# Start-up rescheduled: weight-transpose banks, late output-projection preparation, delayed feed-forward weight loads, and shifted statistics and threshold steps

A Trainium2 kernel in raw Bass, reviewed for correctness before it was run.

## The reference

~~~python
import numpy as np
import jax
import jax.numpy as jnp
def _softmax(x, axis=-1):
    return jax.nn.softmax(x, axis=axis)
def _gelu(x):
    return jax.nn.gelu(x, approximate=True)
def _silu(x):
    return jax.nn.silu(x)
def _sigmoid(x):
    return jax.nn.sigmoid(x)
def _layernorm(x, axis=-1, eps=1e-05):
    m = jnp.mean(x, axis=axis, keepdims=True)
    v = jnp.var(x, axis=axis, keepdims=True)
    return (x - m) / jnp.sqrt(v + eps)
def _scatter_add(tgt, idx, src, axis=0):
    return tgt.at[idx].add(src)
def _segment_sum(src, seg, n):
    return jax.ops.segment_sum(src, seg, n)
kernel_name = 'mk_seq_preln_d1_jaxref_r4_fe9ed5'
def setup_inputs(seed: int=0):
    np.random.seed(seed)
    _w = jnp.asarray
    def _L0_attn_setup():
        import jax, jax.numpy as jnp
        import numpy as np
        MODEL_DIM = 256
        NUM_HEADS = 16
        HEAD_DIM = MODEL_DIM // NUM_HEADS
        WINDOW_SIZE = 64
        BATCH = 1
        SEQ_LEN = 1024
        def local_causal_bias(seq_len, window_size, dtype):
            i = jnp.arange(seq_len)[:, None]
            j = jnp.arange(seq_len)[None, :]
            allowed = (j <= i) & (j > i - window_size)
            neg_inf = jnp.array(-jnp.inf, dtype=dtype)
            return jnp.where(allowed, jnp.array(0.0, dtype=dtype), neg_inf)
        key = jax.random.key(seed)
        k_h, k_q, k_k, k_v, k_o = jax.random.split(key, 5)
        s = 1.0 / np.sqrt(MODEL_DIM)
        hidden = jax.random.normal(k_h, (BATCH, SEQ_LEN, MODEL_DIM), dtype=jnp.float32)
        Wq = jax.random.normal(k_q, (MODEL_DIM, MODEL_DIM), dtype=jnp.float32) * s
        Wk = jax.random.normal(k_k, (MODEL_DIM, MODEL_DIM), dtype=jnp.float32) * s
        Wv = jax.random.normal(k_v, (MODEL_DIM, MODEL_DIM), dtype=jnp.float32) * s
        Wo = jax.random.normal(k_o, (MODEL_DIM, MODEL_DIM), dtype=jnp.float32) * s
        return {'hidden': hidden, 'Wq': Wq, 'Wk': Wk, 'Wv': Wv, 'Wo': Wo}
    _L0_attn_in = _L0_attn_setup()
    def _L0_ffn_setup():
        import jax, jax.numpy as jnp
        import numpy as np
        EPS = 1e-05
        def _quantize(W):
            gamma = jnp.mean(jnp.abs(W))
            return jnp.clip(jnp.round(W / (gamma + EPS)), -1.0, 1.0)
        key = jax.random.key(seed)
        k_x, k_w1, k_b1, k_w2, k_b2 = jax.random.split(key, 5)
        n_embd = 256
        d_ff = 4 * n_embd
        B, S = (4, 1024)
        bound1 = 1.0 / np.sqrt(n_embd)
        bound2 = 1.0 / np.sqrt(d_ff)
        x = jax.random.normal(k_x, (B, S, n_embd), dtype=jnp.float32)
        W1 = jax.random.uniform(k_w1, (d_ff, n_embd), jnp.float32, -bound1, bound1)
        b1 = jax.random.uniform(k_b1, (d_ff,), jnp.float32, -bound1, bound1)
        W2 = jax.random.uniform(k_w2, (n_embd, d_ff), jnp.float32, -bound2, bound2)
        b2 = jax.random.uniform(k_b2, (n_embd,), jnp.float32, -bound2, bound2)
        return {'x': x, 'W1': W1, 'b1': b1, 'W2': W2, 'b2': b2}
    _L0_ffn_in = _L0_ffn_setup()
    _d = {'L0_attn_hidden': _L0_attn_in['hidden'], 'L0_attn_Wq': _L0_attn_in['Wq'], 'L0_attn_Wk': _L0_attn_in['Wk'], 'L0_attn_Wv': _L0_attn_in['Wv'], 'L0_attn_Wo': _L0_attn_in['Wo'], 'L0_ffn_W1': _L0_ffn_in['W1'], 'L0_ffn_b1': _L0_ffn_in['b1'], 'L0_ffn_W2': _L0_ffn_in['W2'], 'L0_ffn_b2': _L0_ffn_in['b2']}
    _x0 = _d['L0_attn_hidden']
    _d['L0_attn_hidden'] = jax.random.normal(jax.random.fold_in(jax.random.key(seed), 1), (4, 2048, 256), dtype=_x0.dtype)
    del _x0
    return _d
def reference(L0_attn_hidden, L0_attn_Wq, L0_attn_Wk, L0_attn_Wv, L0_attn_Wo, L0_ffn_W1, L0_ffn_b1, L0_ffn_W2, L0_ffn_b2):
    def _L0_attn_ref(hidden, Wq, Wk, Wv, Wo):
        import jax, jax.numpy as jnp
        import numpy as np
        MODEL_DIM = 256
        NUM_HEADS = 16
        HEAD_DIM = MODEL_DIM // NUM_HEADS
        WINDOW_SIZE = 64
        BATCH = 1
        SEQ_LEN = 1024
        def local_causal_bias(seq_len, window_size, dtype):
            i = jnp.arange(seq_len)[:, None]
            j = jnp.arange(seq_len)[None, :]
            allowed = (j <= i) & (j > i - window_size)
            neg_inf = jnp.array(-jnp.inf, dtype=dtype)
            return jnp.where(allowed, jnp.array(0.0, dtype=dtype), neg_inf)
        B, S, D = hidden.shape
        def proj(x, W):
            y = jnp.einsum('bsd,ed->bse', x, W)
            return y.reshape(B, S, NUM_HEADS, HEAD_DIM).transpose(0, 2, 1, 3)
        q = proj(hidden, Wq)
        k = proj(hidden, Wk)
        v = proj(hidden, Wv)
        scale = 1.0 / np.sqrt(HEAD_DIM)
        bias = local_causal_bias(S, WINDOW_SIZE, hidden.dtype)
        scores = jnp.einsum('bhqd,bhkd->bhqk', q, k) * scale + bias
        attn = jax.nn.softmax(scores, axis=-1)
        out = jnp.einsum('bhqk,bhkd->bhqd', attn, v)
        out = out.transpose(0, 2, 1, 3).reshape(B, S, D)
        return jnp.einsum('bsd,ed->bse', out, Wo)
    def _L0_ffn_ref(x, W1, b1, W2, b2):
        import jax, jax.numpy as jnp
        import numpy as np
        EPS = 1e-05
        def _quantize(W):
            gamma = jnp.mean(jnp.abs(W))
            return jnp.clip(jnp.round(W / (gamma + EPS)), -1.0, 1.0)
        Wq1 = _quantize(W1)
        Wq2 = _quantize(W2)
        h = jax.nn.relu(jnp.einsum('bsd,fd->bsf', x, Wq1) + b1)
        out = jnp.einsum('bsf,df->bsd', h, Wq2) + b2
        return out
    x = L0_attn_hidden
    x = x + _L0_attn_ref(_layernorm(x, axis=-1), L0_attn_Wq, L0_attn_Wk, L0_attn_Wv, L0_attn_Wo)
    x = x + _L0_ffn_ref(_layernorm(x, axis=-1), L0_ffn_W1, L0_ffn_b1, L0_ffn_W2, L0_ffn_b2)
    return x
_drawn_inputs = setup_inputs
def setup_inputs(seed=0):
    import zlib
    import numpy as np
    out = dict(_drawn_inputs(seed))
    spreads = {}
    factors = {'L0_ffn_b1': 22.137, 'L0_ffn_b2': 64.0}
    for name, (base, spread) in spreads.items():
        noise = np.random.default_rng([zlib.crc32(name.encode()), seed]).standard_normal(out[name].shape)
        drawn = base * np.exp(spread * noise) if base else spread * noise
        out[name] = jnp.asarray(drawn.astype(out[name].dtype))
    for name, factor in factors.items():
        out[name] = (out[name] * factor).astype(out[name].dtype)
    return out
~~~

## The kernel before

This version passed the check below.

Parts that the change does not touch are left out, as marked.

~~~python
import concourse.bass as bass
from concourse import mybir
from contextlib import ExitStack
TOK, D, F = 8192, 256, 1024
CH = 512
NCH = TOK // CH
PER_BATCH = 2048 // CH
NQ = NCH * 16
NEG = -1e30
BIG = 61440.0
NX = 6
PARTS = ((0, 0), (1, 0), (0, 1))
WS = 256.0
V_LATE = 11
A_T, A_Q, A_K, A_V = (1, 2), (6, 14), (6, 15), (8, 12)
A_STATS, A_RSTD, A_NORM = (-24, -16), -9, (-9, -8)
N_STATS, N_RSTD, N_NORM = ((-7, 0, 10), (-6, 1, 16)), (-5, 5, 23), ((0, 9, 23), (0, 11, 24))
Q_DMA, K_DMA, V_DMA, A_CARRY = (7, 20), (14, 19), 15, 1
C_WO, C_STATS, C_RSTD, C_NORM = (7, 10), (8, 13), (10, 15), (10, 15)
C_T, C_F, C_Y = (11, 16), (13, 19), (18, 24)
OUT_DMA, X_DMA = (26, 26), 33
X_LATE = (6, 17, 25)
PV_LAG, O_ADD, O_SPLIT0, O_SPLIT1 = 9, 10, 17, 10
ROUNDED = (0, 1, 4, 5, 7, 9, 10, 12, 13, 14, 15)
L_MAX, L_EXP, L_INV, L_NORM, L_TURN, L_PART = 0, 1, 2, 2, 3, 4
NP = 3
V_CLEAR = (16, 18, 22, 26)
W_ABS, W_TERNARY, W_FOLD = (1, 2, 3, 4), (6, 8, 10, 12, 14, 16, 18, 20), (15, 16, 17, 18, 19, 20)
SLOTS = range(-44, NQ + 48)
def rounded(n):
    return n // 16 * (16 - len(ROUNDED)) + sum(q not in ROUNDED for q in range(n % 16 + 1))
def chunk_at(n, pos, first):
    c, r = divmod(n - pos, 16)
    c += first
    return c if r == 0 and 0 <= c < NCH else None
def stage_a(n, pos):
    return chunk_at(n, pos, 1)
def norm_at(n, pos, front):
    c = stage_a(n, pos)
    return 1 + front.index(n) if n in front else c if c == 0 or c and c > len(front) else None
def v_at(n, t):
    c = stage_a(n, A_V[t])
    return c if t else 1 if n == V_LATE else None if c == 1 else c
def spread(n, pos, soonest):
    c = stage_a(n, pos)
    return 0 if n == soonest - 16 else c or None
def stage_c(n, pos):
    return chunk_at(n, pos, -1)
def group_at(n, lag):
    g, r = divmod(n - lag, 4)
    return g if r == 0 and 0 <= g < 4 * NCH else None
def values_at(n, lag):
    return 0 if n == lag + 2 else group_at(n, lag) or None
def _turns():
    pos = {("C", "wo0"): C_WO[0], ("C", "wo1"): C_WO[1]}
    for h in range(2):
        pos["C", f"t{h}"] = C_T[h]
        pos["C", f"y{h}"] = C_Y[h]
        for f in range(4):
            pos["C", f"f{h}{f}"] = C_F[h] + f
    for i, p in enumerate((A_T[0], A_T[1], A_Q[0], A_K[0], A_V[0], A_V[1], A_Q[1], A_K[1])):
        pos["A", i] = p
    order = [(V_LATE if (stage, c, name) == ("A", 1, 4) else 16 * (c + (1 if stage == "C" else -1)) + p, stage == "A", i, stage, c, name)
             for c in range(NCH) for i, ((stage, name), p) in enumerate(pos.items())]
    turn, holder, nxt = {}, {}, 0
    for slot, _, _, stage, c, name in sorted(order):
        nxt = nxt + 1 if slot >= W_FOLD[5] + 2 else (nxt + 1) % 2
        bank = 4 + nxt % 4
        if stage == "A" and c == 0 and 2 <= name < 6:
            bank = name - 2
        turn[stage, c, name] = bank, holder.get(bank)
# ... lines 72 to 75 left out
TURN, USE, SPLIT = _turns()
def build(nc, x_d, wq_d, wk_d, wv_d, wo_d, w1_d, b1_d, w2_d, b2_d, identf_d, maskf_d, smask_d, kmask_d, out_d):
    f32, f16, b16 = mybir.dt.float32, mybir.dt.float16, mybir.dt.bfloat16
    ALU, ACT, AX = mybir.AluOpType, mybir.ActivationFunctionType, mybir.AxisListType
    x_t = x_d.rearrange("b s d -> (b s) d").rearrange("(c t p) d -> c p t d", p=128, t=4)
    out_t = out_d.rearrange("b s d -> (b s) d").rearrange("(c t p) d -> c p t d", p=128, t=4)
    with ExitStack() as ctx:
        def sb(name, shape, dt):
            return ctx.enter_context(nc.sbuf_tensor(name, shape, dt))
        def sem(name):
            return ctx.enter_context(nc.semaphore(name))
# ... lines 87 to 91 left out
        ones = sb("ones", [128, 256], f16)
        wT = {n: [sb(f"w{n}{p}", [128, 2, 256], f16) for p in "hl"] for n in "qkvo"}
        w1T = sb("w1T", [128, 2, F], f16)
        w1L = sb("w1L", [128, F], f16)
# ... lines 96 to 140 left out
        banks = [ctx.enter_context(nc.psum_tensor(f"ps{i}", [128, 512], f32)) for i in range(8)]
        sbank, pvbank, cbank = banks[0:3], banks[3], banks[6:8]
        d_x = [sem(f"d_x{i}") for i in range(NX)]
        d_xb, d_id, d_m, d_b = sem("d_xb"), sem("d_id"), sem("d_m"), sem("d_b")
        d_w = {n: sem(f"d_w{n}") for n in "qkvo12"}
        d_q = [sem(f"d_q{t}") for t in range(2)]
        d_k = [sem(f"d_k{g}") for g in range(4)]
        d_v = [sem(f"d_v{b}") for b in range(3)]
        d_out = [sem(f"d_out{i}") for i in range(2)]
# ... lines 150 to 154 left out
        s_stC, s_agC, s_mvC, s_xnC = sem("s_stC"), sem("s_agC"), sem("s_mvC"), sem("s_xnC")
        s_const, s_wlo, s_fc = sem("s_const"), sem("s_wlo"), sem("s_fc")
        s_xn0 = sem("s_xn0")
        s_gs, s_thr, s_tb, s_td = sem("s_gs"), sem("s_thr"), sem("s_tb"), sem("s_td")
# ... lines 159 to 165 left out
        s_bz, s_bh, s_bias, s_zq, s_zv = sem("s_bz"), sem("s_bh"), sem("s_bias"), sem("s_zq"), sem("s_zv")
        nat = {n: xs[2 + i // 2][:, 2 * (i % 2):2 * (i % 2) + 2, :] for i, n in enumerate("qkvo")}
        n1, n2 = (vb[2][:, 2 * i:2 * i + 2].rearrange("p m a b c d e -> p (m a b c d e)").bitcast(f32) for i in range(2))
        junk = [hT[i // 2][:, 4 * (i % 2):4 * (i % 2) + 4, :].rearrange("p a b -> p (a b)") for i in range(4)]
        n1, n2 = n1.rearrange("p (a b) -> p a b", b=256), n2.rearrange("p (a b) -> p a b", b=1024)
        smask, kmask = pr[0][:, 0:64].bitcast(f16), pr[0][:, 64:112].bitcast(f16)
        below = hT[1][:, 4:8, :].rearrange("p a b -> p (a b)").bitcast(f32)
        def a_bank(c, w):
            return banks[TURN["A", c, w - 8 * c][0]]
        def c_bank(c, name):
            return banks[TURN["C", c, name][0]]
        def place_k(e, c, t, groups=(0, 1)):
            e.wait_ge(s_alo, 8 * c + 4 + 4 * t)
# ... lines 179 to 183 left out
            for g in (2 * t + i for i in groups):
# ... lines 185 to 188 left out
                if t:
                    e.dma_start(ks[g][:, :, :].rearrange("p m n -> p (m n)"),
                                bass.AP(tensor=src, offset=row, ap=[[2 * w, 64], [0, 2], [1, 2 * w]])).then_inc(d_k[g], 16)
                else:
                    e.dma_start(ks[g][:, 0, :], bass.AP(tensor=src, offset=row, ap=[[2 * w, 64], [0, 2], [1, w]])
                                ).then_inc(d_k[g], 16)
                    e.dma_start(bass.AP(tensor=kw[g][:, :, :].tensor, offset=0, ap=[[2 * 1536, 64], [1, 1536]]),
                                bass.AP(tensor=src, offset=row + w, ap=[[2 * w, 64], [32, 16], [1, 96]])).then_inc(d_k[g], 16)
        def place_q(e, c, t, heads=((0, 1, 2, 3), (0, 1, 2, 3), (0, 1, 2, 3))):
            if c >= 1:
                e.wait_ge(s_sc, 16 * (c - 1) + 8 * t + 8)
            else:
                e.wait_ge(s_zq, 1)
            for (to, v), hs in zip(((qbd[t], 0), (qm, 0), (qbd[t], 1)), heads):
                if to is qm and t == 1:
                    continue
                if to is qm and c == 0:
                    e.wait_ge(s_zm, 1)
                e.wait_ge((s_ahi, s_alo)[v], 8 * c + 3 + 4 * t)
                for h in hs:
                    e.dma_start(bass.AP(tensor=to[:, :, :].tensor, offset=(32 * h + v) * 4096 + 32 * h,
                                        ap=[[2 * 4096, 16], [128, 32], [1, 32]]),
                                qst[t][32 * h:32 * h + 32, v, :]).then_inc(d_q[t], 16)
        NQD, NKD = (12, 8), (2, 1)
        block = ctx.enter_context(nc.Block())
        @block.sync
        def _(e):
# ... lines 216 to 225 left out
            def store(c, u):
                e.wait_ge(s_cdv, USE[c, f"y{u}"] + 1)
                e.dma_start(out_t[c][:, 2 * u:2 * u + 2, :], xs[c % NX][:, 2 * u:2 * u + 2, :]).then_inc(d_out[c % 2], 16)
            e.dma_start(xs[0][:, 0:2, :], x_t[0][:, 0:2, :]).then_inc(d_x[0], 16)
            for t in range(2):
                e.dma_start(nat["q"][:, t, :], wq_d[128 * t:128 * t + 128].rearrange("(g r) d -> r g d", g=2)
                            ).then_inc(d_w["q"], 16)
            e.dma_start(identf[:, :], identf_d).then_inc(d_id, 16)
            e.dma_start(smask, smask_d).then_inc(d_s, 16)
            e.dma_start(nat["v"], wv_d.rearrange("(t p) d -> p t d", p=128)).then_inc(d_w["v"], 16)
            e.dma_start(pr[1][:, :], maskf_d).then_inc(d_m, 16)
            e.wait_ge(s_bz, 1)
            for r in (0, 32):
                e.dma_start(bt[r:r + 1, 0:F], b1_d.rearrange("(a n) -> a n", a=1)).then_inc(d_b, 16)
                e.dma_start(bt[r:r + 1, F:], b2_d.rearrange("(a n) -> a n", a=1)).then_inc(d_b, 16)
            e.dma_start(n1, w1_d.rearrange("(t p) d -> p t d", p=128)).then_inc(d_w["1"], 16)
            e.dma_start(n2, w2_d.rearrange("(t p) f -> p t f", p=128)).then_inc(d_w["2"], 16)
            for n in SLOTS:
                for t in range(2):
                    c = spread(n, Q_DMA[t], A_Q[t] + 2)
                    if c is not None:
                        place_q(e, c, t, ((0, 1, 2, 3), (0, 1, 2, 3), (0, 1, 2, 3) if c or t else (2, 3)))
                    c = spread(n, K_DMA[t], A_K[t] + 2)
                    if c is not None:
                        place_k(e, c, t, (0, 1) if c or t else (1,))
                c = spread(n, V_DMA, 17)
                if c is not None:
                    for m in range(4):
                        place_v(c, m)
                for u in range(2):
                    c = stage_c(n, OUT_DMA[u])
                    if c is not None:
                        store(c, u)
            e.wait_ge(d_out[0], 32 * NCH // 2)
            e.wait_ge(d_out[1], 32 * NCH // 2)
        @block.gpsimd
        def _(e):
            def clear_keys_and_queries():
                e.memset(bt[:, :], 0.0).then_inc(s_bz, 1)
                for t in range(2):
                    ins = e.memset(kst[0][t][:, :, 0:64], 0.0)
# ... lines 267 to 274 left out
            def carry(c):
                for t in range(2):
                    e.wait_ge(s_alo, 8 * (c - 1) + 4 + 4 * t)
                    if c >= 2:
                        for g in (2 * t, 2 * t + 1):
                            e.wait_ge(d_k[g], 16 * NKD[g // 2] * (c - 1))
                    e.tensor_copy(kst[c % 2][t][:, :, 0:64], kst[1 - c % 2][t][:, :, CH:]).then_inc(s_car, 1)
            def clear_values(b, m):
# ... lines 283 to 330 left out
            for n in SLOTS:
# ... lines 332 to 343 left out
                for h in range(2):
                    c = stage_c(n, C_RSTD[h])
                    if c is not None:
                        rstd_c(2 * c + h)
                c = norm_at(n, A_RSTD, N_RSTD)
                if c is not None:
                    rstd_a(c)
                c = stage_a(n, A_CARRY)
                if c is not None and c >= 1:
                    carry(c)
                if n in V_CLEAR:
# ... lines 355 to 361 left out
                gg = group_at(n, O_SPLIT0)
                if gg is not None and gg % 4 == 1:
                    o_split(gg // 4)
        @block.scalar
        def _(e):
            def load_x(c):
                e.dma_start(xs[c % NX][:, :, :], x_t[c]).then_inc(d_x[c % NX], 16)
            def mask_keys():
                e.wait_ge(d_km, 16)
                for g in range(2):
                    e.activation(kw[g][:, :, :], kmask.unsqueeze(1).to_broadcast([128, 16, 96]), ACT.Copy).then_inc(s_kw, 1)
            def masks():
                e.wait_ge(d_id, 16)
                e.activation(identb[:, :], identf[:, :], ACT.Copy)
                e.wait_ge(d_m, 16)
                e.activation(maskf[:, :], pr[1][:, :], ACT.Copy).then_inc(s_mask, 1)
            def weights(ws):
                for w in ws:
                    n, t = "qkvo"[w // 2], w % 2
                    e.wait_ge(s_wp, w + 1)
                    e.activation(wT[n][0][:, t, :], banks[4 + w if w < 4 else 6 + w % 2][:, 0:256], ACT.Copy,
                                 scale=WS * (0.25 if n == "q" else 1.0)).then_inc(s_whi, 1)
            def magnitudes(j):
                e.wait_ge(d_w["1" if j < 2 else "2"], 16)
                w = (n1 if j < 2 else n2).rearrange("p a b -> p (a b)")[:, 1024 * (j % 2):1024 * (j % 2) + 1024]
                e.activation(junk[j], w, ACT.Abs, accum_out=gpart[:, j // 2, j % 2:j % 2 + 1]).then_inc(s_abs, 1)
            def fold_w1(j):
                cols = slice(512 * (j % 2), 512 * (j % 2) + 512)
                dst = (w1T[:, 0, cols], w1L[:, cols], w1T[:, 1, cols])[j // 2]
                e.wait_ge(s_fp, j + 1)
                e.activation(dst, cbank[0][:, :], ACT.Copy).then_inc(s_fe, 1)
            def exps(n):
                p, r, m, bank = pr[n % NP], rsum[n % 4], negm[n % 4], sbank[n % 3]
                e.wait_ge(s_mx, n + 1)
                if n >= NP:
                    e.wait_ge(s_tr, n - NP + 1)
# ... lines 398 to 403 left out
            def high(n):
# ... lines 405 to 408 left out
                e.activation(th[g % 2][:, 384 * (n % 4):384 * (n % 4) + 384], pt[n % 3][:, :],
                             ACT.Copy).then_inc(s_hi, 1)
            def a_norm(c, u):
                e.wait_ge(s_rsA, c + 1)
# ... lines 413 to 427 left out
            def o_high(c):
                e.wait_ge(s_osum, 4 * c + 4)
                if c >= 1:
                    e.wait_ge(s_c, USE[c - 1, "wo1"] + 1)
                e.activation(oT[0][:, 1, :], osum[:, 1, :], ACT.Copy).then_inc(s_ohi, 1)
            def a_t(c, k):
                w = 8 * c + k
                e.wait_ge(s_a, w + 1)
                e.activation(xTA[0][:, k, :], a_bank(c, w)[:, :], ACT.Copy).then_inc(s_ahi, 1)
            def a_q(c, t):
                w = 8 * c + 2 + 4 * t
                e.wait_ge(s_a, w + 1)
                if c >= 1:
                    e.wait_ge(d_q[t], 16 * NQD[t] * c)
                e.activation(qst[t][:, 0, :], a_bank(c, w)[:, :], ACT.Copy, scale=1 / WS).then_inc(s_ahi, 1)
            def a_k(c, t):
                w = 8 * c + 3 + 4 * t
                e.wait_ge(s_a, w + 1)
                if c >= 2:
                    e.wait_ge(s_car, 2 * (c - 2) + t + 1)
                    for g in (2 * t, 2 * t + 1):
                        e.wait_ge(d_k[g], 16 * NKD[g // 2] * (c - 1))
                e.activation(kst[c % 2][t][:, 0, 64:], a_bank(c, w)[:, :], ACT.Copy, scale=1 / WS).then_inc(s_ahi, 1)
            def a_v(c, u):
                w = 8 * c + 4 + u
# ... lines 453 to 455 left out
                e.activation(vd[:, 2 * u:2 * u + 2, :, 0].rearrange("p t g h d -> p (t g) (h d)"),
                             a_bank(c, w)[:, :].rearrange("p (a b) -> p a b", b=64), ACT.Copy, scale=1 / WS).then_inc(s_ahi, 1)
            def o_copy(gg):
                e.wait_ge(s_pv, gg + 1)
                e.activation(ohalf[:, :], pvbank[0:64, :], ACT.Copy).then_inc(s_oc, 1)
            def c_t(c, h):
                e.wait_ge(s_c, USE[c, f"t{h}"] + 1)
                e.activation(xTC[0][:, :, :].rearrange("p a b -> p (a b)"), c_bank(c, f"t{h}")[:, :],
                             ACT.Copy).then_inc(s_chi, 1)
            def c_f(c, h, f):
                e.wait_ge(s_c, USE[c, f"f{h}{f}"] + 1)
                e.activation(hT[0][:, 2 * f:2 * f + 2, :].rearrange("p a b -> p (a b)"), c_bank(c, f"f{h}{f}")[:, :],
                             ACT.Relu).then_inc(s_chi, 1)
            for n in SLOTS:
                if n == SLOTS[0]:
                    e.dma_start(xs[0][:, 2:4, :], x_t[0][:, 2:4, :]).then_inc(d_xb, 16)
                    e.dma_start(kmask, kmask_d).then_inc(d_km, 16)
                    e.dma_start(nat["k"], wk_d.rearrange("(t p) d -> p t d", p=128)).then_inc(d_w["k"], 16)
                    mask_keys()
                if n == -16:
                    load_x(1)
                    weights(range(4))
                    e.dma_start(nat["o"], wo_d.rearrange("(t p) d -> p t d", p=128)).then_inc(d_w["o"], 16)
                    e.wait_ge(s_wlo, 4)
                    load_x(2)
                if n == -12:
                    weights(range(4, 6))
                    masks()
                if n == -6:
                    weights(range(6, 8))
                if n == A_K[0] + 2 - 16:
                    place_q(e, 0, 0, ((), (), (0, 1)))
                    place_k(e, 0, 0, (0,))
                if n in X_LATE:
                    e.wait_ge(s_wlo, 8)
                    load_x(3 + X_LATE.index(n))
                if n in W_ABS:
                    magnitudes(W_ABS.index(n))
                for j in range(6):
                    if n - 1 == W_FOLD[j]:
                        fold_w1(j)
                c = stage_c(n, X_DMA)
                if c is not None and c + NX < NCH:
                    e.wait_ge(d_out[c % 2], 32 * (c // 2 + 1))
                    load_x(c + NX)
                if 0 <= n - L_PART < NQ and (n - L_PART) % 16 not in ROUNDED:
                    high(n - L_PART)
                gg = values_at(n, PV_LAG + 1)
# ... lines 504 to 513 left out
                for t in range(2):
# ... lines 515 to 518 left out
                    if c is not None:
                        a_q(c, t)
                    c = stage_a(n, A_K[t] + 1)
                    if c is not None:
                        a_k(c, t)
# ... lines 524 to 528 left out
                for u in range(2):
                    c = stage_c(n, C_NORM[u])
                    if c is not None:
                        c_norm(c, u)
                    c = norm_at(n, A_NORM[u], N_NORM[u])
                    if c is not None and (c, u) != (0, 1):
                        a_norm(c, u)
                gg = group_at(n, O_SPLIT1)
                if gg is not None and gg % 4 == 3:
                    o_high(gg // 4)
        @block.vector
        def _(e):
# ... lines 541 to 545 left out
                e.memset(mvC[:, :, 2:3], 1e-5)
            def fold_consts():
                e.wait_ge(d_id, 16)
                last = identf[:, 127:128].to_broadcast([128, 128])
                e.tensor_scalar(fold[0][:, :], last, -1.0, None, ALU.mult)
                e.tensor_tensor(fold[1][:, :], identf[:, :], last, ALU.subtract)
                e.tensor_copy(identh[:, :], identf[:, :])
                e.memset(fold[2][:, :], 0.0)
                e.memset(fold[3][:, :], 0.0)
                e.memset(xnC[:, :, D - 1:D], 1.0 + 2.0 ** -12).then_inc(s_fc, 1)
                e.wait_ge(s_fc, 1)
                e.memset(fold[2][0:1, 127:128], 1.0)
                e.memset(fold[3][32:33, 127:128], 4096.0).then_inc(s_fc, 1)
            def weights(ws):
                for w in ws:
                    n, t, bank = "qkvo"[w // 2], w % 2, banks[4 + w if w < 4 else 6 + w % 2]
                    hi, lo, src = wT[n][0][:, t, :], wT[n][1][:, t, :], bank[:, 0:256]
                    e.wait_ge(s_whi, w + 1)
                    e.scalar_tensor_tensor(out=lo, in0=src, scalar=WS * (0.25 if n == "q" else 1.0), in1=hi,
                                           op0=ALU.mult, op1=ALU.subtract).then_inc(s_wlo, 1)
            def bias_low():
                e.wait_ge(s_bh, 1)
                e.tensor_tensor(bp[32:64, :], bt[32:64, :], bp[32:64, :], ALU.subtract).then_inc(s_bias, 1)
            def sums():
                e.wait_ge(s_abs, 4)
                e.tensor_reduce(gsum[:, :], gpart[:, :, :], AX.X, ALU.add).then_inc(s_gs, 1)
            def thresholds():
                e.wait_ge(s_gt, 1)
                e.tensor_scalar(thr[:, :], cbank[0][:, 0:2], 1.0 / (D * F), 1e-5, ALU.mult, ALU.add).then_inc(s_thr, 1)
                e.wait_ge(s_thr, 1)
                e.tensor_scalar(nthr[:, :], thr[:, :], -0.5, None, ALU.mult).then_inc(s_thr, 1)
# ... lines 577 to 614 left out
            def a_stats(c, u):
                e.wait_ge(d_x[c % NX], 16 * (c // NX + 1))
                if c == 0 and u:
                    e.wait_ge(d_xb, 16)
                for t in (2 * u, 2 * u + 1):
# ... lines 620 to 683 left out
                e.tensor_tensor(xTC[1][:, :, :].rearrange("p a b -> p (a b)"), c_bank(c, f"t{h}")[:, :],
                                xTC[0][:, :, :].rearrange("p a b -> p (a b)"),
                                ALU.subtract).then_inc(s_cdv, 1)
            def c_f(c, h, f):
                hi, lo = (hT[p][:, 2 * f:2 * f + 2, :].rearrange("p a b -> p (a b)") for p in range(2))
                e.wait_ge(s_chi, SPLIT[c, f"f{h}{f}"] + 1)
                e.scalar_tensor_tensor(out=lo, in0=c_bank(c, f"f{h}{f}")[:, :], scalar=0.0, in1=hi,
                                       op0=ALU.max, op1=ALU.subtract).then_inc(s_cdv, 1)
            for n in SLOTS:
                if n == SLOTS[0]:
                    consts()
                if n == -16:
                    weights(range(4))
                if n == -12:
                    weights(range(4, 6))
                if n == -6:
                    weights(range(6, 8))
                if n == 2:
                    fold_consts()
                    bias_low()
                if n == W_TERNARY[0] - 2:
                    sums()
                if n == W_TERNARY[0]:
                    thresholds()
                if n - 1 in W_TERNARY:
                    ternary(W_TERNARY.index(n - 1))
                if 0 <= n - L_INV < NQ:
                    inverse(n - L_INV)
                if 0 <= n - L_TURN < NQ:
                    turn(n - L_TURN)
                gg = values_at(n, O_ADD)
                if gg is not None:
                    o_add(gg)
                if 0 <= n - L_MAX < NQ:
                    biggest(n - L_MAX)
                for u in range(2):
                    c = stage_c(n, C_WO[u] + 1)
                    if c is not None:
# ... lines 722 to 732 left out
                for t in range(2):
# ... lines 734 to 737 left out
                    if c is not None:
                        a_q(c, t)
                    c = stage_a(n, A_K[t] + 1)
                    if c is not None:
                        a_k(c, t)
# ... lines 743 to 747 left out
                for u in range(2):
                    c = norm_at(n, A_STATS[u], N_STATS[u])
                    if c is not None:
                        a_stats(c, u)
                        if u:
                            a_aggr(c)
                    c = stage_c(n, C_STATS[u])
                    if c is not None:
                        c_stats(c, u)
                gg = group_at(n, O_SPLIT1)
                if gg is not None and gg % 4 == 3:
                    o_low(gg // 4)
        @block.tensor
        def _(e):
            def weights(ws):
                for w in ws:
                    n, t, bank = "qkvo"[w // 2], w % 2, banks[4 + w if w < 4 else 6 + w % 2]
                    e.wait_ge(d_w[n], 32 if n == "q" else 16)
                    if w >= 4:
                        e.wait_ge(s_wlo, w - 1)
                    for c in range(2):
                        ins = e.transpose(bank[:, c * 128:(c + 1) * 128], nat[n][:, c, t * 128:(t + 1) * 128],
                                          identf[:, :])
                    ins.then_inc(s_wp, 1)
            def mean():
                e.wait_ge(s_gs, 1)
                e.matmul(cbank[0][:, 0:2], onesf[:, 0:128], gsum[:, :], start=True, stop=True).then_inc(s_gt, 1)
            def ternary(j):
                bank = cbank[(j + 1) % 2 if j < 4 else 1]
                if j == 0:
                    e.wait_ge(d_w["1"], 16)
                    e.wait_ge(d_w["2"], 16)
                if j == 1:
                    e.wait_ge(s_thr, 1)
                if j >= 2:
                    e.wait_ge(s_td, j - 1 if j < 4 else j)
                for k in range(4):
                    if j < 4:
                        src = n1[:, 4 * (j % 2) + k, (j // 2) * 128:(j // 2) * 128 + 128]
                    else:
                        f = 2 * (j - 4) + k // 2
                        src = n2[:, k % 2, f * 128:f * 128 + 128]
                    ins = e.transpose(bank[:, k * 128:(k + 1) * 128], src, identf[:, :])
                ins.then_inc(s_tp, 1)
# ... lines 792 to 807 left out
            def scores(n):
                c, g, iq = n // 16, n // 4 % 4, n % 4
                bank = sbank[n % 3]
                first = c % PER_BATCH == 0 and iq == 0
                if n >= 3:
                    e.wait_ge(s_ex, n - 2)
                else:
                    e.wait_ge(s_mask, 1)
                    e.wait_ge(s_alo, n + 3)
                e.wait_ge(d_q[g // 2], 16 * NQD[g // 2] * (c + 1))
                e.wait_ge(d_k[g], 16 * NKD[g // 2] * (c + 1))
                if first:
                    e.matmul(bank[:, 0:384], identb[:, :], maskf[:, :], start=True, stop=False, skip_group_check=True)
                elif g >= 2:
                    ends = bank[:, 0:384].rearrange("p (u j k) -> p u j k", j=3, k=32)[:, :, 0:3:2, :]
                    seen = maskf[:, 288:384].rearrange("p (j k) -> p j k", k=32)[:, 0:3:2, :]
                    e.matmul(ends, identb[:, :], seen.unsqueeze(1).to_broadcast([128, 4, 2, 32]), start=True, stop=False,
                             skip_group_check=True)
                for u in range(4):
                    blk = 4 * iq + u
                    for m in range(2):
                        to = qm if g < 2 and m else qbd[g // 2]
                        keys = kw[g][:, blk, :] if g < 2 and m else ks[g][:, m, 32 * blk:32 * blk + 96]
                        ins = e.matmul(bank[:, 96 * u:96 * u + 96], to[:, g % 2, 128 * blk:128 * blk + 128], keys,
                                       start=(g < 2 and not first and m == 0 and u == 0),
                                       stop=(m == 1 and u == 3), skip_group_check=True)
                ins.then_inc(s_sc, 1)
            def values(gg):
# ... lines 836 to 839 left out
                    e.wait_ge(s_osum, gg)
                else:
                    e.wait_ge(s_alo, 6)
                k0 = 0 if c % PER_BATCH == 0 else -2
                for k in range(k0, 16):
                    i0, i1 = max(k, 0), min(k + 3, 16)
                    off, num = 64 * i0 + 32 * k + 64, i1 - i0
                    lhs = vb[(c if k >= 0 else c - 1) % 3][:, k % 4, k % 16 // 4, g].rearrange("p v h d -> p (v h d)")
                    for tt in (th, tl):
                        rhs = tt[gg % 2][:, off:off + 64 * num].rearrange("p (a b) -> p a b", b=64)[:, :, 0:32]
                        ins = e.matmul(pvbank[:, 32 * i0:32 * i1], lhs, rhs, start=(k == k0 and tt is th),
                                       stop=(k == 15), skip_group_check=True)
                ins.then_inc(s_pv, 1)
            def free(stage, c, name):
                bank, held = TURN[stage, c, name]
                if held is None and bank < 4:
                    return banks[bank]
                if held is None and bank < 6:
                    e.wait_ge(s_wlo, 2)
                elif held is None:
                    e.wait_ge(s_fe, 6)
                    e.wait_ge(s_td, 8)
                elif held[0] == "A":
                    e.wait_ge(s_alo, 8 * held[1] + held[2] + 1)
                else:
                    e.wait_ge(s_cdv, USE[held[1:]] + 1)
                return banks[bank]
            def a_t(c, k):
                bank = free("A", c, k)
                for t in range(4):
                    if t % 2 == 0:
                        e.wait_ge(s_xnA, 2 * c + 1 + t // 2)
                        if c == 0 and t == 2:
                            e.wait_ge(s_xn0, 1)
                    ins = e.transpose(bank[:, 128 * t:128 * t + 128], xnA[:, t, k * 128:(k + 1) * 128], identf[:, :])
                ins.then_inc(s_a, 1)
            def a_qk(c, t, n):
                bank = free("A", c, (2, 6)[t] + "qk".index(n))
                if c == 0:
                    e.wait_ge(s_wlo, 4)
                e.wait_ge(s_ahi, 8 * c + 2)
                m = 0
                for wp, xp in PARTS:
                    if xp:
                        e.wait_ge(s_alo, 8 * c + 2)
                    for k in range(2):
                        ins = e.matmul(bank[:, :], wT[n][wp][:, k, 128 * t:128 * t + 128], xTA[xp][:, k, :],
                                       start=(m == 0), stop=(m == 5))
                        m += 1
                ins.then_inc(s_a, 1)
            def a_v(c, u):
                bank = free("A", c, 4 + u)
                if c == 0:
                    e.wait_ge(s_wlo, 6)
                for t in range(2):
                    m = 0
                    for wp, xp in PARTS:
                        for k in range(2):
                            ins = e.matmul(bank[:, t * 256:(t + 1) * 256],
                                           xTA[xp][:, k, (2 * u + t) * 128:(2 * u + t + 1) * 128],
                                           wT["v"][wp][:, k, :], start=(m == 0), stop=(m == 5))
                            m += 1
                ins.then_inc(s_a, 1)
            def wo(c, u):
# ... lines 904 to 907 left out
                for t in range(2):
                    m = 0
                    for wp, xp in PARTS:
                        for k in range(2):
                            ins = e.matmul(bank[:, t * 256:(t + 1) * 256],
                                           oT[xp][:, k, (2 * u + t) * 128:(2 * u + t + 1) * 128],
                                           wT["o"][wp][:, k, :], start=(m == 0), stop=(m == 5))
                            m += 1
                ins.then_inc(s_c, 1)
# ... lines 917 to 924 left out
            def c_f(c, h, f):
# ... lines 926 to 929 left out
                for j in range(2):
                    ff, o = slice((2 * f + j) * 128, (2 * f + j + 1) * 128), slice(j * 256, j * 256 + 256)
                    for xp in range(2):
                        if xp:
                            e.wait_ge(s_cdv, USE[c, f"t{h}"] + 1)
                        for k in range(2):
                            w = w1L[:, ff] if xp and k else w1T[:, k, ff]
                            ins = e.matmul(bank[:, o], w, xTC[xp][:, k, :], start=(xp + k == 0),
                                           stop=(xp + k == 2))
                ins.then_inc(s_c, 1)
            def c_y(c, h, t):
# ... lines 941 to 943 left out
                for hp, done, count in ((0, s_chi, SPLIT), (1, s_cdv, USE)):
                    for f in range(8):
                        if f % 2 == 0:
                            e.wait_ge(done, count[c, f"f{h}{f // 2}"] + 1)
                        ins = e.matmul(bank[:, o], hT[hp][:, f, t * 128:(t + 1) * 128], w2T[:, f, :],
                                       start=False, stop=(f == 7 and hp == 1))
                if t:
                    ins.then_inc(s_c, 1)
            def idle(count):
                for _ in range(count):
                    e.matmul(banks[3][:, 0:256], ones[:, 0:128], ones[:, :], start=True, stop=True)
            e.wait_ge(s_const, 2)
            idle(28)
            e.wait_ge(d_id, 16)
            for n in SLOTS:
                if n == -16:
                    weights(range(4))
                    idle(4)
                if n == -13:
                    weights(range(4, 6))
                if n == -9:
                    weights(range(6, 8))
                if n == W_TERNARY[0]:
                    mean()
                if n in W_TERNARY:
                    ternary(W_TERNARY.index(n))
                for j in range(6):
                    if n == W_FOLD[j]:
                        fold_w1(j)
                if 0 <= n < NQ:
                    scores(n)
                gg = values_at(n, PV_LAG)
                if gg is not None:
                    values(gg)
                for h in range(2):
                    c = stage_c(n, C_WO[h])
                    if c is not None:
                        wo(c, h)
# ... lines 982 to 992 left out
                for t in range(2):
# ... lines 994 to 997 left out
                    if c is not None:
                        a_qk(c, t, "q")
                    c = stage_a(n, A_K[t])
                    if c is not None:
                        a_qk(c, t, "k")
# ... lines 1003 to 1005 left out
_INS = ["L0_attn_hidden", "L0_attn_Wq", "L0_attn_Wk", "L0_attn_Wv", "L0_attn_Wo",
# ... lines 1007 to 1022 left out
def kernel(**inputs):
# ... lines 1024 to 1028 left out
    for name, a in [(n, inputs[n]) for n in _INS] + list(_constants().items()):
        a = np.ascontiguousarray(a)
        arrays[f"in_{name}"] = a
        args.append(nc.dram_tensor(f"in_{name}", a.shape, mybir.dt.from_np(a.dtype), kind="ExternalInput").ap())
    out = nc.dram_tensor("out", (4, 2048, 256), mybir.dt.float32, kind="ExternalOutput").ap()
# ... lines 1034 to 1037 left out
~~~

## The change

The change shortens the path from launch to the first attention scores. Loads and preparation that chunk 0 does not need early (the output projection, the feed-forward matrices, x chunk 2) move behind the first query and key placement. The query-weight transposes move to PSUM banks 0 and 1, so that banks 4 and 5 are free at once for the first x transposes. The absolute sums, mean, thresholds and normalisation statistics shift a few slots to match, while constant folding and the low bias part move earlier into idle Vector time.

~~~diff
--- before.py
+++ after.py
@@ -13,20 +13,21 @@
 WS = 256.0
 V_LATE = 11
 A_T, A_Q, A_K, A_V = (1, 2), (6, 14), (6, 15), (8, 12)
 A_STATS, A_RSTD, A_NORM = (-24, -16), -9, (-9, -8)
-N_STATS, N_RSTD, N_NORM = ((-7, 0, 10), (-6, 1, 16)), (-5, 5, 23), ((0, 9, 23), (0, 11, 24))
+N_STATS, N_RSTD, N_NORM = ((-9, 5, 10), (-8, 6, 16)), (-7, 7, 23), ((0, 9, 23), (0, 11, 24))
 Q_DMA, K_DMA, V_DMA, A_CARRY = (7, 20), (14, 19), 15, 1
 C_WO, C_STATS, C_RSTD, C_NORM = (7, 10), (8, 13), (10, 15), (10, 15)
 C_T, C_F, C_Y = (11, 16), (13, 19), (18, 24)
 OUT_DMA, X_DMA = (26, 26), 33
 X_LATE = (6, 17, 25)
 PV_LAG, O_ADD, O_SPLIT0, O_SPLIT1 = 9, 10, 17, 10
 ROUNDED = (0, 1, 4, 5, 7, 9, 10, 12, 13, 14, 15)
+W_BANK = (0, 1, 6, 7, 6, 7, 6, 7)
 L_MAX, L_EXP, L_INV, L_NORM, L_TURN, L_PART = 0, 1, 2, 2, 3, 4
 NP = 3
 V_CLEAR = (16, 18, 22, 26)
-W_ABS, W_TERNARY, W_FOLD = (1, 2, 3, 4), (6, 8, 10, 12, 14, 16, 18, 20), (15, 16, 17, 18, 19, 20)
+W_ABS, W_TERNARY, W_FOLD = (2, 3, 4, 5), (6, 8, 10, 12, 14, 16, 18, 20), (15, 16, 17, 18, 19, 20)
 SLOTS = range(-44, NQ + 48)
 def rounded(n):
     return n // 16 * (16 - len(ROUNDED)) + sum(q not in ROUNDED for q in range(n % 16 + 1))
 def chunk_at(n, pos, first):
@@ -237,18 +238,21 @@
             e.wait_ge(s_bz, 1)
             for r in (0, 32):
                 e.dma_start(bt[r:r + 1, 0:F], b1_d.rearrange("(a n) -> a n", a=1)).then_inc(d_b, 16)
                 e.dma_start(bt[r:r + 1, F:], b2_d.rearrange("(a n) -> a n", a=1)).then_inc(d_b, 16)
-            e.dma_start(n1, w1_d.rearrange("(t p) d -> p t d", p=128)).then_inc(d_w["1"], 16)
-            e.dma_start(n2, w2_d.rearrange("(t p) f -> p t f", p=128)).then_inc(d_w["2"], 16)
             for n in SLOTS:
                 for t in range(2):
                     c = spread(n, Q_DMA[t], A_Q[t] + 2)
                     if c is not None:
-                        place_q(e, c, t, ((0, 1, 2, 3), (0, 1, 2, 3), (0, 1, 2, 3) if c or t else (2, 3)))
+                        place_q(e, c, t, ((0, 1, 2, 3), (0, 1, 2, 3), (0, 1, 2, 3) if c or t else ()))
                     c = spread(n, K_DMA[t], A_K[t] + 2)
                     if c is not None:
                         place_k(e, c, t, (0, 1) if c or t else (1,))
+                if n == A_K[0] + 2 - 16:
+                    e.wait_ge(d_q[0], 16 * NQD[0])
+                    e.wait_ge(d_k[0], 16 * NKD[0])
+                    e.dma_start(n1, w1_d.rearrange("(t p) d -> p t d", p=128)).then_inc(d_w["1"], 16)
+                    e.dma_start(n2, w2_d.rearrange("(t p) f -> p t f", p=128)).then_inc(d_w["2"], 16)
                 c = spread(n, V_DMA, 17)
                 if c is not None:
                     for m in range(4):
                         place_v(c, m)
@@ -378,9 +382,9 @@
             def weights(ws):
                 for w in ws:
                     n, t = "qkvo"[w // 2], w % 2
                     e.wait_ge(s_wp, w + 1)
-                    e.activation(wT[n][0][:, t, :], banks[4 + w if w < 4 else 6 + w % 2][:, 0:256], ACT.Copy,
+                    e.activation(wT[n][0][:, t, :], banks[W_BANK[w]][:, 0:256], ACT.Copy,
                                  scale=WS * (0.25 if n == "q" else 1.0)).then_inc(s_whi, 1)
             def magnitudes(j):
                 e.wait_ge(d_w["1" if j < 2 else "2"], 16)
                 w = (n1 if j < 2 else n2).rearrange("p a b -> p (a b)")[:, 1024 * (j % 2):1024 * (j % 2) + 1024]
@@ -474,18 +478,20 @@
                     mask_keys()
                 if n == -16:
                     load_x(1)
                     weights(range(4))
-                    e.dma_start(nat["o"], wo_d.rearrange("(t p) d -> p t d", p=128)).then_inc(d_w["o"], 16)
-                    e.wait_ge(s_wlo, 4)
-                    load_x(2)
                 if n == -12:
                     weights(range(4, 6))
                     masks()
-                if n == -6:
+                if n == 1:
+                    e.dma_start(nat["o"], wo_d.rearrange("(t p) d -> p t d", p=128)).then_inc(d_w["o"], 16)
+                if n == 2:
+                    e.wait_ge(s_wlo, 4)
+                    load_x(2)
+                if n == 5:
                     weights(range(6, 8))
                 if n == A_K[0] + 2 - 16:
-                    place_q(e, 0, 0, ((), (), (0, 1)))
+                    place_q(e, 0, 0, ((), (), (0, 1, 2, 3)))
                     place_k(e, 0, 0, (0,))
                 if n in X_LATE:
                     e.wait_ge(s_wlo, 8)
                     load_x(3 + X_LATE.index(n))
@@ -557,9 +563,9 @@
                 e.memset(fold[2][0:1, 127:128], 1.0)
                 e.memset(fold[3][32:33, 127:128], 4096.0).then_inc(s_fc, 1)
             def weights(ws):
                 for w in ws:
-                    n, t, bank = "qkvo"[w // 2], w % 2, banks[4 + w if w < 4 else 6 + w % 2]
+                    n, t, bank = "qkvo"[w // 2], w % 2, banks[W_BANK[w]]
                     hi, lo, src = wT[n][0][:, t, :], wT[n][1][:, t, :], bank[:, 0:256]
                     e.wait_ge(s_whi, w + 1)
                     e.scalar_tensor_tensor(out=lo, in0=src, scalar=WS * (0.25 if n == "q" else 1.0), in1=hi,
                                            op0=ALU.mult, op1=ALU.subtract).then_inc(s_wlo, 1)
@@ -695,16 +701,17 @@
                 if n == -16:
                     weights(range(4))
                 if n == -12:
                     weights(range(4, 6))
-                if n == -6:
+                if n == 5:
                     weights(range(6, 8))
-                if n == 2:
+                if n == -8:
                     fold_consts()
+                if n == -7:
                     bias_low()
-                if n == W_TERNARY[0] - 2:
+                if n == W_TERNARY[0]:
                     sums()
-                if n == W_TERNARY[0]:
+                if n == W_TERNARY[0] + 1:
                     thresholds()
                 if n - 1 in W_TERNARY:
                     ternary(W_TERNARY.index(n - 1))
                 if 0 <= n - L_INV < NQ:
@@ -760,9 +767,9 @@
         @block.tensor
         def _(e):
             def weights(ws):
                 for w in ws:
-                    n, t, bank = "qkvo"[w // 2], w % 2, banks[4 + w if w < 4 else 6 + w % 2]
+                    n, t, bank = "qkvo"[w // 2], w % 2, banks[W_BANK[w]]
                     e.wait_ge(d_w[n], 32 if n == "q" else 16)
                     if w >= 4:
                         e.wait_ge(s_wlo, w - 1)
                     for c in range(2):
@@ -851,13 +858,11 @@
                                        stop=(k == 15), skip_group_check=True)
                 ins.then_inc(s_pv, 1)
             def free(stage, c, name):
                 bank, held = TURN[stage, c, name]
-                if held is None and bank < 4:
+                if held is None and bank < 6:
                     return banks[bank]
-                if held is None and bank < 6:
-                    e.wait_ge(s_wlo, 2)
-                elif held is None:
+                if held is None:
                     e.wait_ge(s_fe, 6)
                     e.wait_ge(s_td, 8)
                 elif held[0] == "A":
                     e.wait_ge(s_alo, 8 * held[1] + held[2] + 1)
@@ -960,11 +965,11 @@
                     weights(range(4))
                     idle(4)
                 if n == -13:
                     weights(range(4, 6))
-                if n == -9:
+                if n == 4:
                     weights(range(6, 8))
-                if n == W_TERNARY[0]:
+                if n == W_TERNARY[0] + 1:
                     mean()
                 if n in W_TERNARY:
                     ternary(W_TERNARY.index(n))
                 for j in range(6):
~~~

## The check

The check is the build for the chip, then a run in the instruction-level simulator with its race detector on. The run must end, and the outputs must be finite and agree with the reference within bounds. The ways it can end:

A. it passes
B. a data race: two accesses to the same memory (SBUF, PSUM or DRAM) that nothing orders, a PSUM bank conflict among them
C. a semaphore race: a wait that different increments can meet, or an increment or clear that is not ordered with a wait and can change what the wait sees
D. deadlock or hang: instructions wait on each other for ever, whether the build finds the cycle, the simulator stops, or the run times out
E. NaN or inf turns up in an output or on the way
F. wrong values: finite, but they differ from the reference by more than the check allows
G. a read of memory that was never written or still holds another tile's data, or an access out of bounds
H. the build refuses the kernel: no space, an operand or instruction that the hardware rules do not allow, or a check of the builder such as low-precision accumulation
I. the chip stops the program with an error

## The review, before the run

**Banks 6 and 7 around slots 4 to 8 (least trust).**
- `W_BANK = (0, 1, 6, 7, 6, 7, 6, 7)` puts w6 in bank 6 and w7 in bank 7. PE now writes them at `if n == 4: weights(range(6, 8))`. ScalarE and VectorE both read them in their own slot 5, in `weights`.
- The next PE writer of bank 7 is `ternary(0)` at slot 6, since `cbank[(j + 1) % 2 ...]` is `cbank[1]`, which is `banks[7]`. It fills all 512 columns, over the 256 that hold w7.
- For j = 0 it waits only on `d_w["1"]` and `d_w["2"]`. Those are DMA counts from Sync slot -8 and have no link to `s_whi` or `s_wlo`.
- Between the w7 transpose and `ternary(0)`, PE runs only `scores(4)` and `scores(5)`. Neither slot has A-stage work: for c = 1, `A_T` falls at slots 1 and 2, and `A_Q` and `A_K` first at 6.
- `scores(5)` waits for `s_ex >= 3`, which is `exps(2)`, in ScalarE slot 3. That proves nothing about ScalarE or VectorE slot 5.
- Before the change, `mean()` ran at slot 6 ahead of `ternary(0)` and waited on `s_gs`. VectorE raised that in `sums()` at slot 4, after `weights(6..7)` at slot -6, so the order came through `mean`.
- Now `mean()` is at slot 7, behind `ternary(0)`, and that link is gone. No `s_wlo >= 8` wait replaces it on PE.
- Timing does not hide it. After `exps(2)`, ScalarE still has `magnitudes(2)` (1024 columns) and `exps(3)` before its slot 5. PE needs only one score group. If the W2 load is late, it holds `magnitudes(2)` and `ternary(0)` alike, and PE still goes first.
- PE therefore writes bank 7 while both reads of w7 are outstanding. The second half of Wo would take W1 values. The Trainium skill's page "PSUM — Partial Sum Buffer" also forbids unsynchronised engines on one bank and quadrant.

**Bank 6.** w6 is followed by `mean()`, which waits on `s_gs` from VectorE slot 6, after its slot 5 weights. Safe. `ternary(1)` waits on `s_thr`. Safe.

**Banks 0, 1, 4, 5.** (A,0,2) and (A,0,3) take banks 0 and 1, but `a_qk` waits on `s_wlo >= 4` when c is 0, so w0 and w1 have been read. Banks 4 and 5 no longer hold weights, so dropping the wait in `free` is sound. `idle` uses bank 3.

**w4 and w5 over w2 and w3; w6 and w7 over w4 and w5.** `s_wlo >= w - 1` gives 3, 4, 5 and 6, which is right.

**Sync's new waits.** `d_q[0]` gets 8 copies from Sync and 4 from ScalarE: 12 × 16 = 192 = `16 * NQD[0]`. `d_k[0]` gets 2 × 16 = 32. The ScalarE part is at slot -8 and depends on nothing later. No cycle.

**xs[2], xs[3].** `load_x(2)` waits on `s_wlo >= 4`, after q and k are consumed. `load_x(3)` at slot 6 waits on 8, from VectorE slot 5. `nat["o"]` loads at ScalarE slot 1, and PE reads it at slot 4 behind `d_w["o"]`. VectorE statistics for chunk 2 at slots 5 and 6 wait on `d_x[2]`, issued at slot 2.

**Magnitude chain.** ScalarE slots 2 to 5 give `s_abs = 4`, then VectorE `sums` at 6, PE `mean` at 7, VectorE `thresholds` at 7 and `ternary(0)` after it. No cycle.

**Bias and folding.** `fold_consts` needs `d_id`, long arrived. `bias_low` at -7 needs `s_bh`, whose GpSimd producer is not shown. It would deadlock only if it followed `carry(1)`, which needs VectorE slot 0. A small residual risk.

**Statistics.** Chunks 1 to 3 keep the order statistics, rstd, norm (for chunk 1: -9 and -8, -7, 0). Shapes, dtypes and numerics are unchanged.

A 4%, B 84%, C 1%, D 4%, E 1%, F 5%, G 1%, H 0%, I 0%.

Forecast: B.

## The result

The version failed with a data race.

~~~text
PsumBankConflict: PSUM bank conflict (core 0): PE WRITE(ps7) and the earlier Activation READ(ps7) both use PSUM bank 7, partitions 0-31, and nothing orders them: the earlier instruction is Activation instruction #59 and engine PE is only synchronized with Activation instructions through #52. Two engines may not access one 2048-byte PSUM bank within the same 32-partition quadrant at the same time, reads included and whether or not their bytes overlap (here partitions 0-127 on Activation and 0-127 on PE): the bank is one single-ported RAM per partition and the hardware does not arbitrate. On trn2 the NEFF runs to completion and NRT reports TRAINIUM_NC_ERROR_TYPE_PSUM_COLLISION (NRT_EXEC_COMPLETED_WITH_ERR, code 1004), a colliding read can return corrupted data and a colliding Activation or DVE write is mostly dropped; measured for every pairing of a PE write, an Activation read or write and a DVE read or write in one block, clean across quadrants and across banks. Order the two with a semaphore wait, or put them on different banks. (neuron-cc's scheduler fences such pairs, in a pass concourse does not run; Tile serializes the accesses to each PSUM bank.)
Prior Instruction I-3406 : ACT Activation wait:S[s_wp]>=8 out=[dt.float16@woh_set+256:[[512, 128], [1, 256]]] in=[dt.float32@ps7_set:[[512, 128], [1, 256]], 0, 256, 0] func=ActivationFunctionType.Copy  update:S[s_whi]++1
Current Instruction I-10653 :  PE Matmult wait:S[d_w2]>=16 out=[dt.float32@ps7_set:[[512, 128], [1, 128]]] in=[dt.float32@identf_set:[[128, 128], [1, 128]], dt.float32@vb2_set:[[4096, 128], [1, 128]]] start_tensor_calc=True stop_tensor_calc=True is_transpose=True tile_size=(128, 128) tile_position=(0, 0) 
~~~

## The repair

A later version passed the same check. Against the failing version:

~~~diff
--- before.py
+++ after.py
@@ -776,18 +776,19 @@
                         ins = e.transpose(bank[:, c * 128:(c + 1) * 128], nat[n][:, c, t * 128:(t + 1) * 128],
                                           identf[:, :])
                     ins.then_inc(s_wp, 1)
             def mean():
                 e.wait_ge(s_gs, 1)
                 e.matmul(cbank[0][:, 0:2], onesf[:, 0:128], gsum[:, :], start=True, stop=True).then_inc(s_gt, 1)
             def ternary(j):
                 bank = cbank[(j + 1) % 2 if j < 4 else 1]
                 if j == 0:
+                    e.wait_ge(s_wlo, 8)
                     e.wait_ge(d_w["1"], 16)
                     e.wait_ge(d_w["2"], 16)
                 if j == 1:
                     e.wait_ge(s_thr, 1)
                 if j >= 2:
                     e.wait_ge(s_td, j - 1 if j < 4 else j)
                 for k in range(4):
                     if j < 4:
                         src = n1[:, 4 * (j % 2) + k, (j // 2) * 128:(j // 2) * 128 + 128]
~~~

## Why

**The fault.** PE writes PSUM bank 7 for `ternary(0)` without waiting for the readers of the last Wo transpose, w = 7.

`W_BANK = (0, 1, 6, 7, 6, 7, 6, 7)` puts w = 7 in bank 7. The change moved this work late. PE transposes it at `if n == 4: weights(range(6, 8))`. ScalarE and VectorE read the bank at `n == 5`.

In `ternary(j)` the bank is `cbank[(j + 1) % 2 if j < 4 else 1]`. For j = 0 that is `cbank[1]`, which is `banks[7]`. PE reaches it at slot `W_TERNARY[0]`, which is 6.

**Matching the message.** The earlier instruction waits for `S[s_wp]>=8`, reads ps7 and writes `woh_set+256`. That is ScalarE's `weights` at w = 7, since `s_wp, w + 1` is 8 and t = 1. The current instruction is a PE transpose into columns 0 to 127 of ps7, carrying the wait on `d_w2`. That is the k = 0 transpose of `ternary(0)`, with `n1` in vb2 as its source.

**Why nothing orders them.** For j = 0, PE waits only on `d_w["1"]` and `d_w["2"]`. Those count loads that Sync issues in its slot 6 + 2 - 16 = -8. Through chunk 0's query placement they follow `s_wlo >= 4`, but neither depends on the w = 7 increments of `s_whi` or `s_wlo`.

The nearest other link is `scores(5)`, which waits for `s_ex` to reach 3. That follows from `exps(2)`, in ScalarE slot 3, two slots before the w = 7 read. The tool agrees that PE's knowledge of ScalarE stops short: through #52, with the read at #59. Which increment supplied #52 is not settled by the lines shown.

**What used to order them.** The readers ran at slot -6. `mean()` stood before `ternary(0)` in PE slot 6 and waited on `s_gs`, which VectorE raised in `sums()` at slot 4. The score chain probably gave a second link: PE waits on `s_ex`, and ScalarE on `s_mx` before that. VectorE's `biggest` starts at slot 0, after slot -6, though its body is left out.

The change broke both. Moving the readers to slot 5 put them beyond what the score chain covers. Moving `mean()` to slot 7 put its wait behind `ternary(0)`.

**The repair.** One line does it: `e.wait_ge(s_wlo, 8)` under `if j == 0:`. VectorE's `weights` raises `s_wlo` once per w, so 8 means that all eight are done. Its w = 7 instruction itself reads bank 7, and it runs only after `e.wait_ge(s_whi, w + 1)`, which ScalarE's w = 7 read raises. The single wait therefore covers both readers.

It also covers w = 6 in bank 6, because `mean()` follows `ternary(0)` in PE order. This is a real ordering, so it cures the fault and does not merely silence the check. Nothing before VectorE's slot 5 `weights` waits on `ternary`, as far as the lines show, and the repaired version passed.

**Not settled.** The tool named only ScalarE. VectorE's read of bank 7 was equally unordered by the code shown, but no run reports it separately. No run shows whether values would have come out wrong.

## On a chip

Yes, it could do harm when the timing overlaps: the Trainium skill's page "PSUM — Partial Sum Buffer" says that a PE write and a ScalarE read or VectorE read in one bank and quadrant are not arbitrated, raise `PSUM_COLLISION`, and can return corrupted data. By the code, a transpose that lands before the reads also replaces the w = 7 columns with W1 values, so half of Wo would be wrong even without a collision in the same cycle. Whether the timing would overlap on a chip is not run.

## The review in hindsight

The review forecast the right letter and named the exact pair. The deciding step was to take bank 7's last reader (slot 5) and its next writer (`ternary(0)`, slot 6) and to look at what PE runs and waits for in between. The line "`scores(5)` waits for `s_ex >= 3`, which is `exps(2)`, in ScalarE slot 3" closed the last indirect path. The tool's #52 against #59 agrees that PE's knowledge ended before the read.

One account in it is incomplete. "so the order came through `mean`" names a single old link. With the readers at slot -6, the score chain through `s_ex` and `s_mx` very likely ordered them too. The move of the readers to slot 5 was therefore as necessary to the fault as the move of `mean()`. The phrase "have no link to `s_whi` or `s_wlo`" is also too broad: the Sync loads follow `s_ahi >= 3`, and so PE's `s_wlo >= 4` in `a_qk`, though nothing about w = 7.

"Timing does not hide it" argues about which engine arrives first. The conclusion did not need that: the missing ordering was enough for the checker.

## What to carry to other kernels

When work that uses a PSUM bank is moved in a schedule, list the bank's last readers and its next writer again, and find a wait on the writer's engine, ahead of the write, that cannot be met in the new order until those readers have finished. A wait inside a neighbouring helper, here `mean()` with `s_gs`, may have been protecting a different helper, so moving either one can remove protection without deleting any wait. Put the wait at the writer that reuses the bank, on a semaphore raised by each reader or by one that itself waits for the others; a wait on the arrival of the writer's own inputs does not by itself show that the bank is free.
